# A change to a kernel

A Trainium2 kernel in Tile for eight cores. Each change is traced through the code before it is run; then its result is given, and at the end why.

## The inputs

From the reference program:

~~~python
kernel_name = 'mk_vit_tower_postln_d1_tok_img2048_r4_3fd0f7'
~~~

The reference program's inputs, by name, type and shape, before any split over the cores:

~~~text
x: bfloat16 [16, 256, 64, 2]
L0_tok_log_dt: bfloat16 [256]
L0_tok_log_w_real: bfloat16 [256, 64]
L0_tok_w_imag: bfloat16 [256, 64]
L0_attn_ln_w: bfloat16 [512]
L0_attn_ln_b: bfloat16 [512]
L0_attn_W_in: bfloat16 [512, 1536]
L0_attn_W_out: bfloat16 [512, 512]
L0_ffn_w1: bfloat16 [2048, 512]
L0_ffn_g1: bfloat16 [512]
L0_ffn_w2: bfloat16 [2048, 512]
L0_ffn_g2: bfloat16 [512]
L0_ffn_w3: bfloat16 [512, 2048]
L0_ffn_g3: bfloat16 [2048]
~~~

## The kernel

This version passes the check below.

~~~python
import math
import numpy as np
import concourse.tile as tile
from concourse import bass, mybir
F32 = mybir.dt.float32
BF16 = mybir.dt.bfloat16
F16 = mybir.dt.float16
I16 = mybir.dt.int16
Act = mybir.ActivationFunctionType
Alu = mybir.AluOpType
AX = mybir.AxisListType
GROUPS = [list(range(8))]
ALL = ("core_a", "core_b", "hbm")
MAGIC = float(1.5 * 2**23)
HALF = 1536.0
TWO_PI = 6.283185
def input_shard_spec():
    return {
        "x": (None, ALL, None, None),
        "L0_tok_log_dt": (ALL,),
        "L0_tok_log_w_real": (ALL, None),
        "L0_tok_w_imag": (ALL, None),
        "L0_ffn_w1": (ALL, None),
        "L0_ffn_w2": (ALL, None),
        "L0_ffn_w3": (None, ALL),
    }
def _rope_tables():
    d = np.arange(128) % 32
    inv = np.where(d < 16, 10000.0 ** (-(2.0 * (d // 2)) / 16.0), 0.0)
    ang = inv[:, None] * np.arange(256)[None, :]
    return np.concatenate([np.cos(ang), np.sin(ang)], 1).astype(np.float32)
def _const_blob(bf):
    eye = np.eye(128, dtype=np.float32)
    rot = np.zeros((128, 128), np.float32)
    swap = np.zeros((128, 128), np.float32)
    for f in range(128):
        swap[f ^ 1, f] = 1.0
        if f % 32 < 16:
            if f % 2 == 0:
                rot[f + 1, f] = -1.0
            else:
                rot[f - 1, f] = 1.0
    cols = [eye, 2.0 * eye, -eye, rot, swap, np.ones((128, 128), np.float32), _rope_tables()]
    blob = np.concatenate(cols, 1).astype(bf)
    idh = np.eye(128).astype(np.float16).view(np.uint16).view(bf)
    idh2 = (2.0 * np.eye(128)).astype(np.float16).view(np.uint16).view(bf)
    return np.concatenate([blob, idh, idh2], 1)
def _block_diag(bf):
    m = np.zeros((98, 32, 128), np.float32)
    for r in range(3):
        for h in range(32):
            m[32 * r + h, h] = np.arange(128)
    m[96:] = 1.0
    return m.astype(bf)
def _small_consts():
    sm = np.zeros((128, 48), np.float32)
    sm[0::2, 0] = 1.0
    sm[1::2, 0] = -1.0
    sm[:, 1] = -0.5
    sm[:, 2] = 4e-5
    sm[:, 3] = 1e-5
    sm[:, 4:8] = 128.0 * np.arange(4)
    sm[:, 8:12] = np.arange(4)
    sm[:32, 16:48] = np.eye(32)
    return sm
def kernel(tc: tile.TileContext, ins: dict, outs: list) -> None:
    import ml_dtypes
    from contextlib import ExitStack
    nc = tc.nc
    out = outs[0]
    V, S, P, T = nc.vector, nc.scalar, nc.gpsimd, nc.tensor
    bf = ml_dtypes.bfloat16
    cblob = nc.inline_tensor(_const_blob(bf))
    cbd = nc.inline_tensor(_block_diag(bf))
    csm = nc.inline_tensor(_small_consts())
    phase = np.zeros((2, 2, 128), np.float32)
    phase[0, 1, :] = 192.0
    phase[1, 1, 0::2] = 0.25
    cph = nc.inline_tensor(phase.astype(bf))
    with ExitStack() as ctx:
        const = ctx.enter_context(tc.sbuf_pool(name="const", bufs=1))
        wts = ctx.enter_context(tc.sbuf_pool(name="wts", bufs=1))
        small_p = ctx.enter_context(tc.sbuf_pool(name="small", bufs=1))
        blob = const.tile([128, 6 * 128 + 512 + 256], BF16, name="blob")
        ident, ident2, nident, rot, swap, ones = (blob[:, i * 128 : (i + 1) * 128] for i in range(6))
        rope = [blob[:, 768:1024], blob[:, 1024:1280]]
        idh = blob[:, 1280:1408].bitcast(F16)
        idh2 = blob[:, 1408:1536].bitcast(F16)
        sm = const.tile([128, 48], F32, name="sm")
        mhalf = sm[:, 1:2]
        epsb = sm[:, 2:4]
        wtmp = ExitStack()
        wp = wtmp.enter_context(tc.sbuf_pool(name="wtmp", bufs=1, side="right"))
        ssm = ExitStack()
        sp = ssm.enter_context(tc.sbuf_pool(name="ssm", bufs=1))
        psa = ssm.enter_context(tc.psum_pool(name="psA", bufs=1))
        ldh = sp.tile([96, 1], BF16, name="ldh")
        prm = sp.tile([96, 2, 64], BF16, name="prm")
        bd = sp.tile([98, 32, 128], BF16, name="bd")
        L = sp.tile([98, 2, 64, 2], BF16, name="L")
        xc = sp.tile([128, 4, 128], BF16, name="xc")
        wraw = wp.tile([128, 3, 1024], BF16, name="wraw")
        wabs = wp.tile([128, 1024], BF16, name="wabs")
        w16 = wp.tile([128, 3, 1024], F16, name="w16")
        wT = wp.tile([128, 3, 1024], BF16, name="wT")
        onesf = wp.tile([128, 128], F32, name="onesf")
        P.memset(onesf[:], 1.0)
        thrice = lambda ap: ap.unsqueeze(0).to_broadcast([3, 32, ap.shape[-1]])
        nc.scalar.dma_start(out=ldh[:], in_=thrice(ins["L0_tok_log_dt"][:].unsqueeze(1)))
        nc.sync.dma_start(out=prm[:, 1, :], in_=thrice(ins["L0_tok_w_imag"][:, :]))
        nc.sync.dma_start(out=prm[:, 0, :], in_=thrice(ins["L0_tok_log_w_real"][:, :]))
        nc.scalar.dma_start(out=L[96:98, :, :, :].rearrange("k e n p -> k e (n p)"), in_=cph[:])
        nc.sync.dma_start(out=sm[:], in_=csm[:])
        nc.sync.dma_start(out=bd[:, 0:16], in_=cbd[:, 0:16])
        nc.sync.dma_start(out=bd[:, 16:32], in_=cbd[:, 16:32])
        nc.sync.dma_start(out=xc[:].rearrange("q t j -> q t j"),
                          in_=ins["x"][:, :, :, :].rearrange("(t c) h n p -> (c h) t (n p)", t=4))
        nc.sync.dma_start(out=blob[:], in_=cblob[:])
        for k, (nm, j) in enumerate((("L0_ffn_w1", 2), ("L0_ffn_w2", 2), ("L0_ffn_w3", 4))):
            nc.sync.dma_start(out=wraw[:, k, :].rearrange("p (j d) -> p j d", j=j),
                              in_=ins[nm][:, :].rearrange("(j p) d -> p j d", p=128))
        win = wts.tile([128, 4, 1536], BF16, name="win")
        wout = wts.tile([128, 4, 512], BF16, name="wout")
        lnwb = const.tile([128, 2, 4], BF16, name="lnwb")
        lnwbf = const.tile([128, 2, 4], F32, name="lnwbf")
        g12 = const.tile([128, 2, 512], BF16, name="g12")
        g3 = const.tile([128, 2048], BF16, name="g3")
        nc.sync.dma_start(out=win[:], in_=ins["L0_attn_W_in"][:, :].rearrange("(a p) f -> p a f", p=128))
        nc.sync.dma_start(out=lnwb[:, 0, :], in_=ins["L0_attn_ln_w"][:].rearrange("(a p) -> p a", p=128))
        nc.sync.dma_start(out=lnwb[:, 1, :], in_=ins["L0_attn_ln_b"][:].rearrange("(a p) -> p a", p=128))
        nc.sync.dma_start(out=wout[:], in_=ins["L0_attn_W_out"][:, :].rearrange("(a p) f -> p a f", p=128))
        dth = sp.tile([96, 1], F32, name="dth")
        q4 = sp.tile([96, 4, 64], F32, name="q4")
        S.activation(dth[:], ldh[:], Act.Exp)
        S.activation(q4[:, 2, :], prm[:, 0, :], Act.Exp)
        tn = sp.tile([96, 2, 64], F32, name="tn")
        V.tensor_scalar(tn[:, 0, :], prm[:, 1, :], dth[:, 0:1], 1.0 / (2 * math.pi), op0=Alu.mult, op1=Alu.mult)
        V.tensor_scalar(tn[:, 1, :], tn[:, 0, :], MAGIC, -MAGIC, op0=Alu.add, op1=Alu.add)
        V.tensor_scalar(q4[:, 0, :], q4[:, 2, :], dth[:, 0:1], None, op0=Alu.mult)
        V.tensor_tensor(q4[:, 1, :], tn[:, 0, :], tn[:, 1, :], op=Alu.subtract)
        q4d = sp.tile([32, 4, 64, 2], F32, name="q4d")
        P.tensor_copy(q4[:, 3, :], prm[:, 1, :])
        P.tensor_copy(q4d[:], q4[0:32].unsqueeze(3).to_broadcast([32, 4, 64, 2]))
        hi = sp.tile([96, 2, 64], BF16, name="hi")
        r1 = sp.tile([96, 2, 64], F32, name="r1")
        mid = sp.tile([96, 2, 64], BF16, name="mid")
        r2 = sp.tile([96, 2, 64], F32, name="r2")
        V.tensor_copy(hi[:], q4[:, 0:2, :])
        V.tensor_tensor(r1[:], q4[:, 0:2, :], hi[:], op=Alu.subtract)
        V.tensor_copy(mid[:], r1[:])
        V.tensor_tensor(r2[:], r1[:], mid[:], op=Alu.subtract)
        for r, src in enumerate((hi, r1, r2)):
            rs = slice(32 * r, 32 * r + 32)
            V.tensor_copy(L[rs], src[rs].unsqueeze(3).to_broadcast([32, 2, 64, 2]))
        pb = psa.tile([128, 4, 32], F32, name="pb", tag="tr", bufs=2)
        for k in range(4):
            T.transpose(pb[:, k, :], q4d[:, k].rearrange("h n p -> h (n p)"), sm[:32, 16:48])
        b4 = sp.tile([128, 4, 32], F32, name="b4")
        V.tensor_copy(b4[:], pb[:])
        arn, tr_, wrn, wi = (b4[:, k, :] for k in range(4))
        eA = sp.tile([128, 32], F32, name="eA")
        th = sp.tile([128, 32], F32, name="th")
        am = sp.tile([128, 4, 32], F32, name="am")
        pmag = sp.tile([128, 4, 32], F32, name="pmag")
        inner = lambda ap: ap.unsqueeze(1).to_broadcast([128, 4, 32])
        P.tensor_tensor(am[:], inner(arn), sm[:, 4:8].unsqueeze(2).to_broadcast([128, 4, 32]), op=Alu.mult)
        with tc.high_priority():
            S.activation(eA[:], arn, Act.Exp, scale=-1.0)
            last_exp = S.activation(pmag[:], am[:], Act.Exp, scale=-1.0)
        sh = sp.tile([128, 32], F32, name="sh")
        sth = sp.tile([128, 32], F32, name="sth")
        t128 = sp.tile([128, 2, 32], F32, name="t128")
        V.tensor_scalar(t128[:, 0, :], tr_, 128.0, None, op0=Alu.mult)
        V.tensor_scalar(t128[:, 1, :], t128[:, 0, :], MAGIC, -MAGIC, op0=Alu.add, op1=Alu.add)
        V.tensor_tensor(t128[:, 0, :], t128[:, 0, :], t128[:, 1, :], op=Alu.subtract)
        ya = sp.tile([128, 2, 4, 32], F32, name="ya")
        V.tensor_tensor(ya[:, 0], inner(t128[:, 0, :]), sm[:, 8:12].unsqueeze(2).to_broadcast([128, 4, 32]), op=Alu.mult)
        V.tensor_scalar(ya[:, 1], ya[:, 0], 192.0, None, op0=Alu.add)
        V.tensor_scalar(ya[:, 0], ya[:, 0], 192.25, None, op0=Alu.add)
        pcs = sp.tile([128, 2, 4, 32], F32, name="pcs")
        sn = sp.tile([128, 32, 128], F16, name="sn")
        with tc.issue_after(last_exp.ins):
            S.activation(th[:], arn, Act.Tanh, scale=-0.5)
            S.activation(sh[:], tr_, Act.Sin, scale=TWO_PI / 2)
            S.activation(sth[:], tr_, Act.Sin, scale=TWO_PI)
            S.activation(pcs[:].rearrange("p k a h -> p (k a h)"),
                         ya[:].rearrange("p k a h -> p (k a h)").bitcast(I16)[:, 0::2], Act.Sin, scale=TWO_PI / 65536)
            for q in range(8):
                pe = psa.tile([128, 512], F32, name="pe", tag="pe", bufs=4)
                T.matmul(pe[:], lhsT=L[:, 1].rearrange("k n p -> k (n p)"),
                         rhs=bd[:, 4 * q : 4 * q + 4, :].rearrange("k h b -> k (h b)"), start=True, stop=True)
                last_sin = S.activation(sn[:, 4 * q : 4 * q + 4, :].rearrange("p h b -> p (h b)"),
                                        pe[:].bitcast(I16)[:, 0::2], Act.Sin, scale=TWO_PI / 65536)
        t12 = sp.tile([128, 2, 16, 32], F16, name="t12")
        pt = psa.tile([128, 512], BF16, name="pt", tag="tr", bufs=2)
        for t in range(4):
            T.transpose(pt[:, t * 128 : (t + 1) * 128], xc[:, t, :], ident)
        flat = lambda ap: ap.rearrange("p c h -> p (c h)")
        t1n = sp.tile([128, 512], BF16, name="t1n")
        V.tensor_copy(t1n[:], pt[:])
        P.tensor_copy(flat(t12[:, 0]), t1n[:])
        pt2 = psa.tile([128, 512], F32, name="pt2", tag="tr", bufs=2)
        T.matmul(pt2[:], lhsT=swap, rhs=t1n[:], start=True, stop=True)
        V.tensor_copy(flat(t12[:, 1]), pt2[:])
        G = sp.tile([128, 8, 32], F32, name="G")
        Er, Ei, Gr, Gi, D, tm, tm2, em1 = (G[:, i, :] for i in range(8))
        P.tensor_tensor(D, wrn, wrn, op=Alu.mult)
        P.tensor_tensor(tm2, wi, wi, op=Alu.mult)
        P.tensor_tensor(D, D, tm2, op=Alu.add)
        V.reciprocal(D, D)
        V.scalar_tensor_tensor(em1, eA[:], 1.0, th[:], op0=Alu.add, op1=Alu.mult)
        V.scalar_tensor_tensor(tm, sh[:], 2.0, sh[:], op0=Alu.mult, op1=Alu.mult)
        V.tensor_tensor(Ei, eA[:], sth[:], op=Alu.mult)
        V.tensor_tensor(tm, tm, eA[:], op=Alu.mult)
        V.tensor_tensor(Gr, Ei, wi, op=Alu.mult)
        V.tensor_tensor(Er, em1, tm, op=Alu.subtract)
        V.tensor_tensor(Gi, Ei, wrn, op=Alu.mult)
        V.tensor_tensor(tm, Er, wrn, op=Alu.mult)
        V.tensor_tensor(tm2, Er, wi, op=Alu.mult)
        V.tensor_tensor(Gr, Gr, tm, op=Alu.subtract)
        V.tensor_tensor(Gi, Gi, tm2, op=Alu.add)
        V.scalar_tensor_tensor(Gr, Gr, 2.0, D, op0=Alu.mult, op1=Alu.mult)
        V.scalar_tensor_tensor(Gi, Gi, -2.0, D, op0=Alu.mult, op1=Alu.mult)
        P.tensor_tensor(pcs[:], pcs[:], pmag[:].unsqueeze(1).to_broadcast([128, 2, 4, 32]), op=Alu.mult)
        Wc = sp.tile([128, 2, 4, 32], F32, name="Wc")
        tw = sp.tile([128, 2, 4, 32], F32, name="tw")
        Wb = sp.tile([128, 2, 4, 32], F16, name="Wb")
        Grb, Gib = inner(Gr), inner(Gi)
        P.tensor_tensor(Wc[:, 1], pcs[:, 1], Grb, op=Alu.mult)
        V.tensor_tensor(tw[:, 1], pcs[:, 0], Gib, op=Alu.mult)
        V.tensor_tensor(Wc[:, 0], pcs[:, 0], Grb, op=Alu.mult)
        V.tensor_tensor(tw[:, 0], pcs[:, 1], Gib, op=Alu.mult)
        V.scalar_tensor_tensor(Wb[:, 1], Wc[:, 1], -1.0, tw[:, 1], op0=Alu.mult, op1=Alu.subtract)
        V.tensor_tensor(Wc[:, 0], Wc[:, 0], tw[:, 0], op=Alu.subtract)
        V.tensor_scalar(Wb[:, 0], Wc[:, 0], sm[:, 0:1], None, op0=Alu.mult)
        Z = sp.tile([128, 2, 4, 16, 32], F16, name="Z")
        for a in range(4):
            for w in (1, 0):
                (P if w and a < 2 else V).tensor_tensor(
                    Z[:, w, a], t12[:, w], Wb[:, w, a, :].unsqueeze(1).to_broadcast([128, 16, 32]), op=Alu.mult)
        E = sp.tile([128, 32, 128], F16, name="E")
        mag = sp.tile([128, 32, 128], F16, name="mag")
        send = sp.tile([128, 16, 4, 32], F16, name="send")
        for q in range(8):
            hs = slice(4 * q, 4 * q + 4)
            pm = psa.tile([128, 512], F32, name="pm", tag="pe", bufs=4)
            T.matmul(pm[:], lhsT=L[:, 0].rearrange("k n p -> k (n p)"),
                     rhs=bd[:, hs, :].rearrange("k h b -> k (h b)"), start=True, stop=True)
            with tc.issue_after(last_sin.ins):
                last_mag = S.activation(mag[:, hs, :].rearrange("p h b -> p (h b)"), pm[:], Act.Exp, scale=-1.0)
            V.tensor_tensor(E[:, hs, :], sn[:, hs, :], mag[:, hs, :], op=Alu.mult)
        for q in range(8):
            px = psa.tile([128, 4, 4, 16], F32, name="px", tag="px", bufs=2)
            for hh in range(4):
                h = 4 * q + hh
                for w in range(2):
                    T.matmul(px[:, hh].rearrange("p a c -> p (a c)"), lhsT=E[:, h, :],
                             rhs=Z[:, w, :, :, h].rearrange("p a c -> p (a c)"), start=w == 0, stop=w == 1,
                             skip_group_check=True)
            o_, i_ = send[:, :, :, 4 * q : 4 * q + 4], px[:].rearrange("p h a c -> p c a h")
            if q >= 4 and q % 2 == 0:
                with tc.issue_after(last_mag.ins):
                    S.copy(o_, i_)
            else:
                last_send = V.tensor_copy(o_, i_)
        xg = wts.tile([128, 8, 256], F16, name="xg")
        with tc.collective(replica_groups=GROUPS, shared_outs=[xg[:]], sems=1) as cc:
            (recv,) = cc.sems
            inc = cc.remote_dma_broadcast_einops(
                xg[:], send[:].rearrange("p (s c) a h -> p s (c a h)", s=8), remote_sem=recv,
                rearrange="R P S F -> S P R F")
            cc.wait_inc(recv, inc, acquire=[xg[:]])
        ssm.close()
        wps = ExitStack()
        psw = wps.enter_context(tc.psum_pool(name="psW", bufs=1))
        wsum = wp.tile([128, 3], F32, name="wsum")
        wall = wp.tile([128, 8, 3], F32, name="wall")
        with tc.issue_after(last_send.ins):
            V.tensor_reduce(wsum[:, 2:3], wraw[:, 2, :], axis=AX.X, op=Alu.add, apply_absolute_value=True)
        with tc.issue_after(last_mag.ins):
            for k in range(2):
                S.activation(wabs[:], wraw[:, k, :], Act.Abs, accum_out=wsum[:, k : k + 1])
        with tc.issue_after(last_send.ins):
            V.tensor_copy(lnwbf[:], lnwb[:])
        with tc.collective(replica_groups=GROUPS, shared_outs=[wall[:]], sems=1) as cc:
            (recv,) = cc.sems
            inc = cc.remote_dma_broadcast_einops(wall[:], wsum[:], remote_sem=recv, repeat="R p f -> S p R f")
            cc.wait_inc(recv, inc, acquire=[wall[:]])
        nc.sync.dma_start(out=g12[:, 0, :], in_=ins["L0_ffn_g1"][:].unsqueeze(0).to_broadcast([128, 512]))
        nc.sync.dma_start(out=g12[:, 1, :], in_=ins["L0_ffn_g2"][:].unsqueeze(0).to_broadcast([128, 512]))
        nc.sync.dma_start(out=g3[:], in_=ins["L0_ffn_g3"][:].unsqueeze(0).to_broadcast([128, 2048]))
        wtot = wp.tile([128, 3], F32, name="wtot")
        V.tensor_reduce(wtot[:], wall[:].rearrange("p r k -> p k r"), axis=AX.X, op=Alu.add)
        ps_s = psw.tile([128, 3], F32, name="ps_s", tag="tr", bufs=1)
        T.matmul(ps_s[:], lhsT=onesf[:], rhs=wtot[:], start=True, stop=True)
        smean = small_p.tile([128, 3], F32, name="smean")
        V.tensor_scalar(smean[:], ps_s[:], 1.0 / (2048 * 512), None, op0=Alu.mult)
        thr = small_p.tile([128, 2, 3], F32, name="thr")
        V.tensor_scalar(thr[:, 0, :], smean[:], 1e-8, 2.0 * math.atanh(0.5), op0=Alu.add, op1=Alu.mult)
        V.reciprocal(thr[:, 1, :], thr[:, 0, :])
        wps.close()
        xv = xg[:].rearrange("p r (c a h) -> p r c a h", c=2, a=4)
        qz = ctx.enter_context(tc.sbuf_pool(name="qz", bufs=2, reuse_waits="tile"))
        att = ExitStack()
        ap_ = att.enter_context(tc.sbuf_pool(name="att", bufs=1, reuse_waits="tile"))
        aw = att.enter_context(tc.sbuf_pool(name="attw", bufs=2, reuse_waits="tile"))
        psb = ctx.enter_context(tc.psum_pool(name="psB", bufs=1, reuse_waits="tile"))
        def bank(shape, dt, name):
            return psb.tile(shape, dt, name=name, tag="bank", bufs=8)
        qbd = ap_.tile([128, 4, 2, 2, 4, 128], BF16, name="qbd")
        P.memset(qbd[:].rearrange("p g b c h q -> p (g b c h q)").bitcast(F32), 0.0)
        vt = ap_.tile([128, 4, 16, 33], BF16, name="vt")
        P.memset(vt[:, :, :, 32:33], 1.0)
        xp = ap_.tile([128, 2, 4, 256], F16, name="xp")
        for c in range(2):
            for a in range(4):
                V.tensor_copy(xp[:, c, a, :].rearrange("p (r h) -> p r h", r=8), xv[:, :, c, a, :])
        def x2_into(ps, tt_i, stop):
            c, half = divmod(tt_i, 2)
            for a in range(4):
                T.matmul(ps[:, a * 128 : (a + 1) * 128], lhsT=xp[:, c, a, 128 * half : 128 * half + 128],
                         rhs=idh2, start=(a == 0), stop=stop and a == 3, skip_group_check=True)
        def rstd_of(dst, var, eps, n=1):
            V.tensor_scalar(dst, var, eps, None, op0=Alu.add)
            P.tensor_tensor(dst, dst, mhalf if n == 1 else mhalf.to_broadcast([128, n]), op=Alu.pow)
        xnT = ap_.tile([128, 4, 512], BF16, name="xnT")
        px2s = []
        mv = ap_.tile([128, 4, 4], F32, name="mv")
        for i in range(4):
            px2 = bank([128, 512], F32, "px2")
            x2_into(px2, i, True)
            px2s.append(px2)
            st = aw.tile([128, 6], F32, name="st")
            V.bn_stats(st[:], px2[:])
            V.bn_aggr(mv[:, i, 0:2], st[:])
            if i % 2:
                cs = slice(i - 1, i + 1)
                rstd_of(mv[:, cs, 2], mv[:, cs, 1], 4e-5, 2)
                V.scalar_tensor_tensor(mv[:, cs, 3], mv[:, cs, 0], -1.0, mv[:, cs, 2], op0=Alu.mult, op1=Alu.mult)
        for c in range(2):
            ptr = [bank([128, 2, 256], BF16, f"ptr{a}") for a in range(2)]
            for half in range(2):
                i = 2 * c + half
                xn = aw.tile([128, 512], BF16, name="xn")
                if half == 0:
                    S.activation(xn[:], px2s[i][:], Act.Identity, bias=mv[:, i, 3:4], scale=mv[:, i, 2:3])
                else:
                    V.tensor_scalar(xn[:], px2s[i][:], mv[:, i, 0:1], mv[:, i, 2:3], op0=Alu.subtract, op1=Alu.mult)
                for a in range(4):
                    T.transpose(ptr[a // 2][:, a % 2, half * 128 : half * 128 + 128], xn[:, a * 128 : a * 128 + 128], ident)
            for a in range(4):
                if a % 2:
                    S.activation(xnT[:, a, c * 256 : c * 256 + 256], ptr[a // 2][:, a % 2, :], Act.Identity,
                                 bias=lnwbf[:, 1, a : a + 1], scale=lnwbf[:, 0, a : a + 1])
                else:
                    V.tensor_scalar(xnT[:, a, c * 256 : c * 256 + 256], ptr[a // 2][:, a % 2, :], lnwbf[:, 0, a : a + 1],
                                    lnwbf[:, 1, a : a + 1], op0=Alu.mult, op1=Alu.add)
        for i in range(4):
            pv = bank([128, 512], F32, "pv")
            for a in range(4):
                T.matmul(pv[:], lhsT=xnT[:, a, i * 128 : (i + 1) * 128], rhs=win[:, a, 1024:1536], start=a == 0, stop=a == 3)
            S.copy(vt[:, i, :, 0:32], pv[:].rearrange("p (h d) -> p h d", d=32))
        kk = ap_.tile([128, 4, 512], BF16, name="kk")
        ropeb = [r.unsqueeze(1).to_broadcast([128, 2, 256]) for r in rope]
        two = lambda ap: ap.rearrange("p (b s) -> p b s", b=2)
        def qk_tile(f):
            pq = bank([128, 512], F32, "pq")
            for a in range(4):
                T.matmul(pq[:], lhsT=win[:, a, f * 128 : (f + 1) * 128], rhs=xnT[:, a, :], start=a == 0, stop=a == 3)
            q0 = aw.tile([128, 512], BF16, name="q0")
            S.copy(q0[:], pq[:])
            return lambda: qk_rot(f, q0)
        def qk_rot(f, q0):
            pr = bank([128, 512], F32, "pr")
            T.matmul(pr[:], lhsT=rot, rhs=q0[:], start=True, stop=True)
            q1 = aw.tile([128, 512], BF16, name="q1")
            q2 = aw.tile([128, 512], BF16, name="q2")
            rope_op = P.tensor_tensor(two(q2[:]), two(q0[:]), ropeb[0], op=Alu.mult)
            V.tensor_tensor(two(q1[:]), two(pr[:]), ropeb[1], op=Alu.mult)
            if f >= 4:
                V.tensor_tensor(kk[:, f - 4, :], q1[:], q2[:], op=Alu.add)
            else:
                for h in range(4):
                    rs = slice(32 * h, 32 * h + 32)
                    V.tensor_tensor(qbd[rs, f, :, :, h, :].rearrange("p b c q -> p (b c) q"),
                                    q1[rs, :].rearrange("p (t q) -> p t q", t=4),
                                    q2[rs, :].rearrange("p (t q) -> p t q", t=4), op=Alu.add)
            return rope_op
        ctxq = ap_.tile([128, 4, 512], BF16, name="ctxq")
        sc = 1.0 / math.sqrt(32.0)
        wall3 = wts.tile([128, 8, 3, 1024], BF16, name="wall3")
        w1T, w2T = (wall3[:, :, k, :].rearrange("p r (a f) -> p r a f", a=4) for k in range(2))
        w3T = wall3[:, :, 2, :].rearrange("p r (a f) -> p r a f", a=2)
        def ternary(k):
            V.tensor_scalar(w16[:, k, :], wraw[:, k, :], thr[:, 1, k : k + 1], HALF, op0=Alu.mult, op1=Alu.add)
            V.tensor_scalar(w16[:, k, :], w16[:, k, :], HALF - 1.0, HALF + 1.0, op0=Alu.max, op1=Alu.min)
            pw = bank([128, 1024], F16, "pw")
            nj, na = (2, 4) if k < 2 else (4, 2)
            for a in range(na):
                for j in range(nj):
                    T.transpose(pw[:, (a * nj + j) * 128 : (a * nj + j + 1) * 128],
                                w16[:, k, (j * na + a) * 128 : (j * na + a + 1) * 128], idh)
            S.activation(wT[:, k, :], pw[:], Act.Copy, bias=-HALF)
        units = [(0, g, qc) for g in range(4) for qc in range(2)] + [(1, g, qc) for qc in range(2) for g in range(4)]
        mxs, pTs = {}, {}
        def stage_max(u):
            b, g, qc = units[u]
            mx = aw.tile([128, 4], BF16, name="mx", bufs=3)
            for hp in range(2):
                ps1 = bank([128, 2, 256], F32, "ps1")
                for j in range(2):
                    T.matmul(ps1[:, j, :], lhsT=qbd[:, g, b, qc, 2 * hp + j, :],
                             rhs=kk[:, g, b * 256 : b * 256 + 256], start=True, stop=True)
                V.tensor_reduce(mx[:, 2 * hp : 2 * hp + 2], ps1[:], axis=AX.X, op=Alu.max)
            mxs[u] = mx
        def stage_exp(u):
            b, g, qc = units[u]
            pTs[u] = []
            for kc in range(2):
                ps2 = bank([128, 4, 128], F32, "ps2")
                T.matmul(ps2[:].rearrange("p h q -> p (h q)"),
                         lhsT=kk[:, g, b * 256 + kc * 128 : b * 256 + kc * 128 + 128],
                         rhs=qbd[:, g, b, qc, :, :].rearrange("p h q -> p (h q)"), start=True, stop=False,
                         skip_group_check=True)
                for h in range(4):
                    T.matmul(ps2[:, h, :], lhsT=mxs[u][:, h : h + 1].to_broadcast([128, 128]), rhs=nident,
                             start=False, stop=True, skip_group_check=True)
                p_ = aw.tile([128, 4, 128], BF16, name="pT", bufs=6)
                S.activation(p_[:], ps2[:], Act.Exp, scale=sc)
                pTs[u].append(p_)
        def stage_ctx(u):
            b, g, qc = units[u]
            pc = bank([128, 4, 33], F32, "pc")
            for h in range(4):
                for kc in range(2):
                    T.matmul(pc[:, h, :], lhsT=pTs[u][kc][:, h, :], rhs=vt[:, 2 * b + kc, 4 * g + h, :],
                             start=kc == 0, stop=kc == 1, skip_group_check=True)
            rec = aw.tile([128, 4, 1], F32, name="rec")
            V.reciprocal(rec[:], pc[:, :, 32:33])
            V.tensor_tensor(ctxq[:, 2 * b + qc, g * 128 : (g + 1) * 128].rearrange("p (h d) -> p h d", h=4),
                            pc[:, :, 0:32], rec[:].to_broadcast([128, 4, 32]), op=Alu.mult)
        h1 = wts.tile([128, 4, 512], F32, name="h1")
        mv1 = small_p.tile([128, 4, 4], F32, name="mv1")
        scal = small_p.tile([128, 4, 40], F32, name="scal")
        state = [dict() for _ in range(4)]
        def project(i):
            pt_ = bank([128, 512], BF16, "ptc")
            for g in range(4):
                T.transpose(pt_[:, g * 128 : g * 128 + 128], ctxq[:, i, g * 128 : g * 128 + 128], ident)
            cT = aw.tile([128, 512], BF16, name="cT")
            S.copy(cT[:], pt_[:])
            return lambda: project2(i, cT)
        def project2(i, cT):
            po = bank([128, 512], F32, "po")
            x2_into(po, i, False)
            for g in range(4):
                T.matmul(po[:], lhsT=cT[:, g * 128 : g * 128 + 128], rhs=wout[:, g, :], start=False, stop=g == 3,
                         skip_group_check=True)
            st = aw.tile([128, 6], F32, name="st2")
            V.bn_stats(st[:], po[:])
            V.bn_aggr(mv1[:, i, 0:2], st[:])
            rstd_of(mv1[:, i, 2:3], mv1[:, i, 1:2], 1e-5)
            V.scalar_tensor_tensor(mv1[:, i, 3:4], mv1[:, i, 0:1], -1.0, mv1[:, i, 2:3], op0=Alu.mult, op1=Alu.mult)
            S.activation(h1[:, i, :], po[:], Act.Identity, bias=mv1[:, i, 3:4], scale=mv1[:, i, 2:3])
            col = lambda j, n=1: scal[:, i, j : j + n]
            V.tensor_scalar(col(0), mv1[:, i, 1:2], mv1[:, i, 2:3], mv1[:, i, 2:3], op0=Alu.mult, op1=Alu.mult)
            rstd_of(col(0), col(0), 1e-8)
            hgs = []
            for w in range(2):
                hg = qz.tile([128, 512], F32, name=f"hg{w}", bufs=1)
                P.tensor_tensor(hg[:], h1[:, i, :], g12[:, w, :], op=Alu.mult)
                V.tensor_reduce(col(2 + w), hg[:], axis=AX.X, op=Alu.max, apply_absolute_value=True)
                hgs.append(hg)
            V.tensor_scalar(col(4, 2), col(2, 2), col(0), 1e-4, op0=Alu.mult, op1=Alu.max)
            V.reciprocal(col(6, 2), col(4, 2))
            V.tensor_scalar(col(8, 2), col(6, 2), 127.0, col(0), op0=Alu.mult, op1=Alu.mult)
            V.scalar_tensor_tensor(col(10, 2), col(4, 2), 0.5 / 127.0, atn[:, 0:2], op0=Alu.mult, op1=Alu.mult)
            return lambda: quant_x2(i, hgs)
        def quant_x2(i, hgs):
            col = lambda j, n=1: scal[:, i, j : j + n]
            xqT = []
            for w in range(2):
                xq = qz.tile([128, 512], F16, name=f"xq{w}", bufs=1)
                V.tensor_scalar(xq[:], hgs[w][:], col(8 + w), HALF, op0=Alu.mult, op1=Alu.add)
                pt = bank([128, 512], F16, "ptq")
                for a in range(4):
                    T.transpose(pt[:, a * 128 : a * 128 + 128], xq[:, a * 128 : a * 128 + 128], idh)
                xt = qz.tile([128, 4, 128], BF16, name=f"xt{w}", bufs=4)
                S.activation(xt[:].rearrange("p a t -> p (a t)"), pt[:], Act.Copy, bias=-HALF)
                xqT.append(xt)
            state[i].update(col=col, xqT=xqT)
        lnp = small_p.tile([128, 2, 3], F32, name="lnp")
        S.activation(lnp[:, 0, :], smean[:], Act.Ln, bias=1.0, scale=1.0)
        S.activation(lnp[:, 1, :], smean[:], Act.Ln, bias=1.0, scale=-1.0)
        atn = small_p.tile([128, 3], F32, name="atn")
        V.tensor_tensor(atn[:], lnp[:, 0, :], lnp[:, 1, :], op=Alu.subtract)
        hhs, hg3s, hqs = {}, {}, {}
        def up(i, n):
            col, xqT = state[i]["col"], state[i]["xqT"]
            if n == 0:
                hhs[i] = fw1.tile([128, 2048], BF16, name="hh")
                hg3s[i] = fw1.tile([128, 2048], BF16, name="hg3")
            hh, hg3 = hhs[i], hg3s[i]
            ns = slice(n * 512, n * 512 + 512)
            pab = []
            for w, wt in enumerate((w1T, w2T)):
                p_ = bank([128, 512], F32, f"pu{w}")
                for a in range(4):
                    T.matmul(p_[:], lhsT=xqT[w][:, a, :], rhs=wt[:, 2 * n : 2 * n + 2, a, :], start=a == 0, stop=a == 3)
                pab.append(p_)
            sl = fw1.tile([128, 512], F32, name="sl", bufs=3)
            S.activation(sl[:], pab[0][:], Act.Silu, scale=col(10))
            V.tensor_tensor(hh[:, ns], sl[:], pab[1][:], op=Alu.mult)
            junk = fw1.tile([128, 512], BF16, name="junk", bufs=1)
            S.activation(junk[:], hh[:, ns], Act.Square, accum_out=col(12 + n))
            P.tensor_tensor(hg3[:, ns], hh[:, ns], g3[:, ns], op=Alu.mult)
            V.tensor_reduce(col(16 + n), hg3[:, ns], axis=AX.X, op=Alu.max, apply_absolute_value=True)
        def qk_pair(g):
            rk = qk_tile(4 + g)
            rq = qk_tile(g)
            rk()
            return rq()
        qk_pair(0)
        qk_pair(1)
        rots, proj, quant = {}, {}, {}
        def side(t):
            if t in (0, 2):
                rots["k"] = qk_tile(6 + t // 2)
            if t in (1, 3):
                rots["k"]()
                rots["q"] = qk_tile(2 + t // 2)
                rots["q"]()
            if t in (4, 5, 6):
                ternary(t - 4)
            for i, t0 in ((0, 7), (1, 9), (2, 13)):
                if t == t0:
                    proj[i] = project(i)
                if t == t0 + 1:
                    quant[i] = proj[i]()
                if t == t0 + 4 and i < 2:
                    quant[i]()
        stage_max(0)
        stage_max(1)
        stage_exp(0)
        for t in range(16):
            if t + 2 < 16:
                stage_max(t + 2)
            side(t)
            if t + 1 < 16:
                stage_exp(t + 1)
            stage_ctx(t)
            if t == 6:
                with tc.collective(replica_groups=GROUPS, shared_outs=[wall3[:]], sems=1) as cc:
                    d = wall3[:].rearrange("p r k f -> p r (k f)")
                    inc = cc.remote_dma_broadcast_einops(d, wT[:].rearrange("p k f -> p (k f)"), remote_sem=cc.sems[0],
                                                         repeat="R p f -> S p R f")
                    cc.wait_inc(cc.sems[0], inc, acquire=[wall3[:]])
                wtmp.close()
                fw1 = ctx.enter_context(tc.sbuf_pool(name="fw1", bufs=2, side="right", reuse_waits="tile"))
        up(0, 0)
        proj[3] = project(3)
        up(0, 1)
        quant[3] = proj[3]()
        quant[2]()
        up(0, 2)
        up(0, 3)
        up(1, 0)
        quant[3]()
        hold = P.tensor_copy(scal[:, 3, 39:40], scal[:, 3, 8:9])
        tc.hold_ready_signals(GROUPS, hold.ins)
        att.close()
        fw = ctx.enter_context(tc.sbuf_pool(name="ffw", bufs=2, reuse_waits="tile"))
        og = ctx.enter_context(tc.sbuf_pool(name="og", bufs=1))
        oall = og.tile([128, 8, 4, 512], BF16, name="oall")
        outv = out[:, :, :].rearrange("(r c) (k p) d -> p r (c k) d", r=8, k=2)
        def scales(i):
            col, hg3 = state[i]["col"], hg3s[i]
            V.tensor_reduce(col(20), col(12, 4), axis=AX.X, op=Alu.add)
            V.tensor_reduce(col(21), col(16, 4), axis=AX.X, op=Alu.max)
            V.tensor_tensor(col(22), col(11), col(11), op=Alu.mult)
            V.scalar_tensor_tensor(col(23), col(20), 1.0 / 2048, col(22), op0=Alu.mult, op1=Alu.mult)
            rstd_of(col(23), col(23), 1e-8)
            V.tensor_tensor(col(24), col(23), col(11), op=Alu.mult)
            V.tensor_scalar(col(25), col(21), col(24), 1e-4, op0=Alu.mult, op1=Alu.max)
            V.reciprocal(col(26), col(25))
            V.tensor_scalar(col(27), col(26), 127.0, col(24), op0=Alu.mult, op1=Alu.mult)
            V.scalar_tensor_tensor(col(28), col(25), 0.5 / 127.0, atn[:, 2:3], op0=Alu.mult, op1=Alu.mult)
            hq = fw.tile([128, 2048], F16, name="hq")
            hqs[i] = (hq, fw.tile([128, 16, 128], BF16, name="hqT", bufs=3))
            for u in range(2):
                V.tensor_scalar(hq[:, 1024 * u : 1024 * u + 1024], hg3[:, 1024 * u : 1024 * u + 1024], col(27), HALF,
                                op0=Alu.mult, op1=Alu.add)
        def turn(i, u):
            hq, hqT = hqs[i]
            pt = bank([128, 1024], F16, "pth")
            for k in range(8):
                T.transpose(pt[:, k * 128 : k * 128 + 128], hq[:, (8 * u + k) * 128 : (8 * u + k + 1) * 128], idh)
            S.activation(hqT[:, 8 * u : 8 * u + 8, :].rearrange("p k t -> p (k t)"), pt[:], Act.Copy, bias=-HALF)
        pys = {}
        def down(i, u):
            col, hqT = state[i]["col"], hqs[i][1]
            if u == 0:
                pys[i] = bank([128, 512], F32, "py")
            py = pys[i]
            for k in range(8 * u, 8 * u + 8):
                T.matmul(py[:], lhsT=hqT[:, k, :], rhs=w3T[:, k // 2, k % 2, :], start=k == 0, stop=k == 15)
            if u == 0:
                return
            z = fw.tile([128, 512], F32, name="z")
            V.scalar_tensor_tensor(z[:], py[:], col(28), h1[:, i, :], op0=Alu.mult, op1=Alu.add)
            V.bn_stats(col(29, 6), z[:])
            V.bn_aggr(col(35, 2), col(29, 6))
            rstd_of(col(37), col(36), 1e-5)
            zo = fw.tile([128, 512], BF16, name="zo")
            V.tensor_scalar(zo[:], z[:], col(35), col(37), op0=Alu.subtract, op1=Alu.mult)
            inc = cc.remote_dma_broadcast_einops(oall[:, :, i, :], zo[:], remote_sem=cc.sems[i], repeat="R p f -> S p R f")
            cc.wait_inc(cc.sems[i], inc, acquire=[oall[:, :, i, :]])
            nc.sync.dma_start(out=outv[:, :, i, :], in_=oall[:, :, i, :])
        plan = "S00 U11 U12 T00 T01 U13 S10 D00 D01 U20 U21 T10 T11 U22 U23 S20 U30 U31 T20 T21 U32 U33 S30 "
        plan += "D10 D11 D20 T30 T31 D21 D30 D31"
        step = {"U": up, "S": lambda i, u: scales(i), "T": turn, "D": down}
        with tc.collective(replica_groups=GROUPS, shared_outs=[oall[:, :, i, :] for i in range(4)], sems=4) as cc:
            for p in plan.split():
                step[p[0]](int(p[1]), int(p[2]))
~~~

## The check

Each version is built for the chip and then run in the instruction-level simulator with its race detector on. The run must end, and the outputs must be finite and agree with the reference within bounds. A version can fail by a data race, a semaphore race, a deadlock, NaN or inf, wrong values, a read of memory that it has not written, or a refusal by the build. The simulator fills memory that was never written with NaN and refuses most reads of bytes that still belong to an earlier tile. Tile gives a tile its slot at its first write; tiles of one tag take their slots in the order in which the code first writes them, while other ready work may be reordered; a deadlock over slots is found when the kernel is built.

## Change 1, to the kernel above

~~~diff
--- before.py
+++ after.py
@@ -260,7 +260,7 @@
             o_, i_ = send[:, :, :, 4 * q : 4 * q + 4], px[:].rearrange("p h a c -> p c a h")
             if q >= 4 and q % 2 == 0:
                 with tc.issue_after(last_mag.ins):
-                    S.copy(o_, i_)
+                    last_acopy = S.copy(o_, i_)
             else:
                 last_send = V.tensor_copy(o_, i_)
         xg = wts.tile([128, 8, 256], F16, name="xg")
@@ -271,13 +271,11 @@
                 rearrange="R P S F -> S P R F")
             cc.wait_inc(recv, inc, acquire=[xg[:]])
         ssm.close()
-        wps = ExitStack()
-        psw = wps.enter_context(tc.psum_pool(name="psW", bufs=1))
         wsum = wp.tile([128, 3], F32, name="wsum")
         wall = wp.tile([128, 8, 3], F32, name="wall")
         with tc.issue_after(last_send.ins):
             V.tensor_reduce(wsum[:, 2:3], wraw[:, 2, :], axis=AX.X, op=Alu.add, apply_absolute_value=True)
-        with tc.issue_after(last_mag.ins):
+        with tc.issue_after(last_acopy.ins):
             for k in range(2):
                 S.activation(wabs[:], wraw[:, k, :], Act.Abs, accum_out=wsum[:, k : k + 1])
         with tc.issue_after(last_send.ins):
@@ -289,16 +287,6 @@
         nc.sync.dma_start(out=g12[:, 0, :], in_=ins["L0_ffn_g1"][:].unsqueeze(0).to_broadcast([128, 512]))
         nc.sync.dma_start(out=g12[:, 1, :], in_=ins["L0_ffn_g2"][:].unsqueeze(0).to_broadcast([128, 512]))
         nc.sync.dma_start(out=g3[:], in_=ins["L0_ffn_g3"][:].unsqueeze(0).to_broadcast([128, 2048]))
-        wtot = wp.tile([128, 3], F32, name="wtot")
-        V.tensor_reduce(wtot[:], wall[:].rearrange("p r k -> p k r"), axis=AX.X, op=Alu.add)
-        ps_s = psw.tile([128, 3], F32, name="ps_s", tag="tr", bufs=1)
-        T.matmul(ps_s[:], lhsT=onesf[:], rhs=wtot[:], start=True, stop=True)
-        smean = small_p.tile([128, 3], F32, name="smean")
-        V.tensor_scalar(smean[:], ps_s[:], 1.0 / (2048 * 512), None, op0=Alu.mult)
-        thr = small_p.tile([128, 2, 3], F32, name="thr")
-        V.tensor_scalar(thr[:, 0, :], smean[:], 1e-8, 2.0 * math.atanh(0.5), op0=Alu.add, op1=Alu.mult)
-        V.reciprocal(thr[:, 1, :], thr[:, 0, :])
-        wps.close()
         xv = xg[:].rearrange("p r (c a h) -> p r c a h", c=2, a=4)
         qz = ctx.enter_context(tc.sbuf_pool(name="qz", bufs=2, reuse_waits="tile"))
         att = ExitStack()
@@ -314,15 +302,14 @@
         xp = ap_.tile([128, 2, 4, 256], F16, name="xp")
         for c in range(2):
             for a in range(4):
-                V.tensor_copy(xp[:, c, a, :].rearrange("p (r h) -> p r h", r=8), xv[:, :, c, a, :])
+                (S.copy if c else V.tensor_copy)(xp[:, c, a, :].rearrange("p (r h) -> p r h", r=8), xv[:, :, c, a, :])
         def x2_into(ps, tt_i, stop):
             c, half = divmod(tt_i, 2)
             for a in range(4):
                 T.matmul(ps[:, a * 128 : (a + 1) * 128], lhsT=xp[:, c, a, 128 * half : 128 * half + 128],
                          rhs=idh2, start=(a == 0), stop=stop and a == 3, skip_group_check=True)
         def rstd_of(dst, var, eps, n=1):
-            V.tensor_scalar(dst, var, eps, None, op0=Alu.add)
-            P.tensor_tensor(dst, dst, mhalf if n == 1 else mhalf.to_broadcast([128, n]), op=Alu.pow)
+            P.scalar_tensor_tensor(dst, var, eps, mhalf if n == 1 else mhalf.to_broadcast([128, n]), op0=Alu.add, op1=Alu.pow)
         xnT = ap_.tile([128, 4, 512], BF16, name="xnT")
         px2s = []
         mv = ap_.tile([128, 4, 4], F32, name="mv")
@@ -355,11 +342,6 @@
                 else:
                     V.tensor_scalar(xnT[:, a, c * 256 : c * 256 + 256], ptr[a // 2][:, a % 2, :], lnwbf[:, 0, a : a + 1],
                                     lnwbf[:, 1, a : a + 1], op0=Alu.mult, op1=Alu.add)
-        for i in range(4):
-            pv = bank([128, 512], F32, "pv")
-            for a in range(4):
-                T.matmul(pv[:], lhsT=xnT[:, a, i * 128 : (i + 1) * 128], rhs=win[:, a, 1024:1536], start=a == 0, stop=a == 3)
-            S.copy(vt[:, i, :, 0:32], pv[:].rearrange("p (h d) -> p h d", d=32))
         kk = ap_.tile([128, 4, 512], BF16, name="kk")
         ropeb = [r.unsqueeze(1).to_broadcast([128, 2, 256]) for r in rope]
         two = lambda ap: ap.rearrange("p (b s) -> p b s", b=2)
@@ -375,17 +357,16 @@
             T.matmul(pr[:], lhsT=rot, rhs=q0[:], start=True, stop=True)
             q1 = aw.tile([128, 512], BF16, name="q1")
             q2 = aw.tile([128, 512], BF16, name="q2")
-            rope_op = P.tensor_tensor(two(q2[:]), two(q0[:]), ropeb[0], op=Alu.mult)
+            (V if f % 4 < 2 else P).tensor_tensor(two(q2[:]), two(q0[:]), ropeb[0], op=Alu.mult)
             V.tensor_tensor(two(q1[:]), two(pr[:]), ropeb[1], op=Alu.mult)
             if f >= 4:
-                V.tensor_tensor(kk[:, f - 4, :], q1[:], q2[:], op=Alu.add)
+                (V if f < 6 else P).tensor_tensor(kk[:, f - 4, :], q1[:], q2[:], op=Alu.add)
             else:
                 for h in range(4):
                     rs = slice(32 * h, 32 * h + 32)
-                    V.tensor_tensor(qbd[rs, f, :, :, h, :].rearrange("p b c q -> p (b c) q"),
+                    (P if f >= 2 and h == 3 else V).tensor_tensor(qbd[rs, f, :, :, h, :].rearrange("p b c q -> p (b c) q"),
                                     q1[rs, :].rearrange("p (t q) -> p t q", t=4),
                                     q2[rs, :].rearrange("p (t q) -> p t q", t=4), op=Alu.add)
-            return rope_op
         ctxq = ap_.tile([128, 4, 512], BF16, name="ctxq")
         sc = 1.0 / math.sqrt(32.0)
         wall3 = wts.tile([128, 8, 3, 1024], BF16, name="wall3")
@@ -489,11 +470,6 @@
                 S.activation(xt[:].rearrange("p a t -> p (a t)"), pt[:], Act.Copy, bias=-HALF)
                 xqT.append(xt)
             state[i].update(col=col, xqT=xqT)
-        lnp = small_p.tile([128, 2, 3], F32, name="lnp")
-        S.activation(lnp[:, 0, :], smean[:], Act.Ln, bias=1.0, scale=1.0)
-        S.activation(lnp[:, 1, :], smean[:], Act.Ln, bias=1.0, scale=-1.0)
-        atn = small_p.tile([128, 3], F32, name="atn")
-        V.tensor_tensor(atn[:], lnp[:, 0, :], lnp[:, 1, :], op=Alu.subtract)
         hhs, hg3s, hqs = {}, {}, {}
         def up(i, n):
             col, xqT = state[i]["col"], state[i]["xqT"]
@@ -520,8 +496,31 @@
             rq = qk_tile(g)
             rk()
             return rq()
+        def v_tile(i):
+            pv = bank([128, 512], F32, "pv")
+            for a in range(4):
+                T.matmul(pv[:], lhsT=xnT[:, a, i * 128 : (i + 1) * 128], rhs=win[:, a, 1024:1536], start=a == 0, stop=a == 3)
+            S.copy(vt[:, i, :, 0:32], pv[:].rearrange("p (h d) -> p h d", d=32))
+        v_tile(0)
+        v_tile(1)
         qk_pair(0)
+        v_tile(2)
+        v_tile(3)
         qk_pair(1)
+        wtot = wp.tile([128, 3], F32, name="wtot")
+        V.tensor_reduce(wtot[:], wall[:].rearrange("p r k -> p k r"), axis=AX.X, op=Alu.add)
+        ps_s = bank([128, 3], F32, "ps_s")
+        T.matmul(ps_s[:], lhsT=onesf[:], rhs=wtot[:], start=True, stop=True)
+        smean = small_p.tile([128, 3], F32, name="smean")
+        V.tensor_scalar(smean[:], ps_s[:], 1.0 / (2048 * 512), None, op0=Alu.mult)
+        thr = small_p.tile([128, 2, 3], F32, name="thr")
+        V.tensor_scalar(thr[:, 0, :], smean[:], 1e-8, 2.0 * math.atanh(0.5), op0=Alu.add, op1=Alu.mult)
+        V.reciprocal(thr[:, 1, :], thr[:, 0, :])
+        lnp = small_p.tile([128, 2, 3], F32, name="lnp")
+        S.activation(lnp[:, 0, :], smean[:], Act.Ln, bias=1.0, scale=1.0)
+        S.activation(lnp[:, 1, :], smean[:], Act.Ln, bias=1.0, scale=-1.0)
+        atn = small_p.tile([128, 3], F32, name="atn")
+        V.tensor_tensor(atn[:], lnp[:, 0, :], lnp[:, 1, :], op=Alu.subtract)
         rots, proj, quant = {}, {}, {}
         def side(t):
             if t in (0, 2):
~~~

### Trace

1. The hunks in order.
 - `last_acopy = S.copy(o_, i_)` names the ScalarE evacuation of `px`.
 - The `psw` pool (PSUM) is dropped, and the two Abs activations move from behind `last_mag` to behind `last_acopy`.
 - The block `wtot`, `ps_s`, `smean`, `thr` and `wps.close()` is removed here.
 - The `xp` copies for c=1 move to ScalarE.
 - `rstd_of` becomes one `P.scalar_tensor_tensor`, where it was a V add and a P pow.
 - The `pv` loop is removed from its old place.
 - In `qk_rot`, `q2`, the `kk` add and one `qbd` quarter change engine, and `return rope_op` goes.
 - `lnp` and `atn` are removed from before `up`.
 - `v_tile` is added and interleaved with `qk_pair`; the `wtot` to `atn` chain returns after `qk_pair(1)`, with `ps_s` in tag "bank".

2. `last_acopy`: is it bound before use? The condition is `q >= 4 and q % 2 == 0`. q=0..3 take V, q=4 binds, q=5 takes V, q=6 binds last, q=7 sets `last_send`. Both are ScalarE instructions, as the Abs ones are, so the edge stays on one engine. The q=6 copy needs `px` from matmuls on `E` and `Z`, none of which reads `wabs` or `wsum`. The edge cannot form a cycle. The Abs pair still reads `wraw[:, 0]` and `wraw[:, 1]`, loaded by DMA, and writes `wsum[:, 0:1]` and `wsum[:, 1:2]`; the V reduce writes `wsum[:, 2:3]`. All three columns are written before the send.

3. PSUM pools. psA holds tag tr 2, pe 4, px 2, which is 8 banks. It is closed by `ssm.close()`. Formerly psW took one bank and closed before psB opened. Now psB's 8 "bank" slots lie directly over psA's 8. Could `px2` be written while a `px` bank is still being read? `px2` reads `xp`, which reads `xg`, which arrives after the send, and the send reads what the last `px` copies wrote. Locally the data order already covers all the `px` banks. The pe banks were read by the Sin and Exp activations feeding `E`, and the tr banks feed `b4`, `t1n` and `t12`, all upstream of `send`. So even without the pool's own release waits, every psA reader precedes the first psB matmul. Bank reuse is closed by `acquire=[xg[:]]`.

4. Banks in psB. Allocations: `px2` ×4 are 1 to 4, `ptr0`, `ptr1` for c=0 are 5, 6, and c=1 gives 7, 8. `v_tile(0)` is 9 and needs a bank released, likely that of `px2` 0, whose reader is `xn` for i=0. `v_tile(1)` is 10. `qk_pair(0)`: pq, pq, pr, pr are 11 to 14. `v_tile(2)`, `v_tile(3)` are 15, 16. `qk_pair(1)` is 17 to 20, and `ps_s` is 21. Every one has a reader that needs no later bank: `S.copy` for pv, `S.copy` to q0 for pq, V mult for pr, V scale for `ps_s`. Then `stage_max(0)` takes 22, 23. A [128, 3] F32 tile is 12 bytes, inside one 2 KiB bank.

5. Could waiting on `ps_s` hang? It needs `wtot`, which needs `wall` from all eight cores, each sending `wsum`. `wsum` depends only on `wraw` and instructions before the attention part. No core's `wsum` needs a psB bank. The chain runs one way, so the wait ends. The removed block carried no explicit wait; `cc.wait_inc(recv, inc, acquire=[wall[:]])` remains where it was, before the moved reader.

6. Moved names. `wtot` sits in `wp`, which stays open until `wtmp.close()` at t == 6; `w16` and `wT` in the same pool are also first written after `att` opens. `onesf` in `wp` is written by `P.memset` at the start. `smean`, `thr`, `lnp`, `atn` are in `small_p`, which never closes early. Readers: `ternary` uses `thr` first at t=4, and `project2` uses `atn` first at t=8 through `proj[0]()`. Both closures are called after the assignments. `v_tile` reads `xnT`, `win`, all written earlier. No name is undefined.

7. `vt`: the first reader is `stage_ctx(0)` on `vt[:, 0, ...]` and `vt[:, 1, ...]`; all four tiles are filled before the t loop. Columns 0:32 come from `S.copy`, column 32 from the memset. Units with b=1 read 2 and 3, also filled.

8. `xp` by ScalarE: c=1, a=0..3, source `xv[:, :, 1, a, :]` is [128, 8, 32] F16 in SBUF, destination the same count. ScalarE may read and write SBUF, and F16 values survive the F16 to F16 copy exactly. Tiles i=2, 3 read the c=1 half, ordered by the tile's tracked writes.

9. `rstd_of`: formula is (var + eps) pow mhalf, with mhalf = -0.5 from `sm[:, 1] = -0.5`. That matches the former two operations, including operand order. Shapes: `mv[:, cs, 2]` and `mv[:, cs, 1]` are [128, 2], mhalf broadcast to [128, 2]; the scalar calls are [128, 1] throughout. For `rstd_of(col(0), col(0), 1e-8)` the input and output are the same bytes at the same index, harmless element by element. All operands are in SBUF F32: `mv`, `mv1`, `scal`, so the rule that GpSimd cannot reach PSUM (the Trainium skill, PSUM) is kept. Is the two-op instruction accepted on GpSimd? Pow was already executed there as a tensor_tensor op, and V already uses this instruction form elsewhere; the Trainium skill does not say whether this form is refused on GpSimd. This remains the open risk.

10. `qk_rot` engines. For f=2,3: `q2` by P, `q1` by V from `pr` in PSUM, then h=0..2 by V and h=3 by P on partitions 96:128. P reads `q1`, `q2` in SBUF, never `pr`. For f=6,7: P adds into `kk`. For f=0,1,4,5: V does all. The Trainium skill (GPSIMD Engine Reference) warns that a later Pool instruction reading partitions another core wrote needs a wait. Here P's reads of `q2` at 96:128 match cores 6 and 7, which also wrote them, and cross-engine reads of `q1` get tracked dependencies. V's inputs `q1[rs]`, `q2[rs]` start in the same quadrant. The h=3 slice's earlier memset of `qbd` is by P, same partitions.

11. Does anything use the lost return value? `qk_pair` now returns None, and its two calls drop it; `rots["q"]()` drops it too. With `q0`, `q1`, `q2` at bufs=2, the f=4 and f=0 tiles fit in two slots, and the next pair waits for V and P readers that need nothing from it.

12. Forecast. Orders, slots and values all close. The riskiest new access is psB laid directly on psA's banks, closed by the `xg` acquire that lies behind every psA reader; the residual doubt is whether `P.scalar_tensor_tensor` with pow is accepted by the build. The version is expected to pass.

Verdict before the run: it passes the check (chance of passing: 83 in 100).

### Result

The version was refused by the build.

~~~text
ValueError: I-457: Engine Pool is invalid for TensorScalarPtr instruction. Must be DVE. A scalar_tensor_tensor runs only on the Vector engine (DVE), and the compiler refuses the program. Use nc.vector.scalar_tensor_tensor
~~~

## Trying a fix

Steps 9 and 12 named this as the open risk. I-457 refuses a `scalar_tensor_tensor` on Pool, and `rstd_of` issues the only one, with `P`. The add and the pow have to be two instructions again, the pow staying on `P` in its accepted `tensor_tensor` form.

~~~diff
--- before.py
+++ after.py
@@ -310,5 +310,6 @@
                          rhs=idh2, start=(a == 0), stop=stop and a == 3, skip_group_check=True)
         def rstd_of(dst, var, eps, n=1):
-            P.scalar_tensor_tensor(dst, var, eps, mhalf if n == 1 else mhalf.to_broadcast([128, n]), op0=Alu.add, op1=Alu.pow)
+            V.tensor_scalar(dst, var, eps, None, op0=Alu.add)
+            P.tensor_tensor(dst, dst, mhalf if n == 1 else mhalf.to_broadcast([128, n]), op=Alu.pow)
         xnT = ap_.tile([128, 4, 512], BF16, name="xnT")
         px2s = []
~~~

The two restored lines are the pair that the passing version ran, so the refusal goes and the value stays (var + eps) to the power -0.5. No tile or slot is added. A second fault may have been hidden, since the build stopped here: the moved `ps_s` chain inside the open `wp` and `psB` pools, or the reordered Abs pair. The remaining Pool calls are `tensor_tensor`, `tensor_copy` and `memset`, which were accepted before. A pass is likely. Chance of passing: 83 in 100.

The patched version passed the check.

The run confirms that splitting `rstd_of` clears the refusal and that the rest of change 1, as patched, passes the check; the patched version was not run on a chip. The patch cures the fault and adds no order beyond the two-instruction form. It gives up one part of the change, the power and its add as a single Pool instruction. The code shows no other `scalar_tensor_tensor` on `P` to mend.

## Why change 1 failed

The deciding rule comes from the build's message: a `scalar_tensor_tensor` runs only on the Vector engine. Operands, shapes and order play no part. What protected these lines before the change was the split in `rstd_of`: the add was a `V.tensor_scalar` and the power a `P.tensor_tensor`, while each `scalar_tensor_tensor` of the kernel was issued on `V`.

The trace in hindsight. Step 9 met the line and let it through. It wrote "Pow was already executed there as a tensor_tensor op, and V already uses this instruction form elsewhere". The first fact concerns another instruction and the second another engine; neither shows the fused form legal on `P`. The step named the open risk, yet step 12 repeated it as "residual doubt" and ranked the version a pass.

The printed code gave a warning, though no proof: before the change every `scalar_tensor_tensor` is on `V`, while `P` carries only `tensor_tensor`, `tensor_copy` and `memset`, and the power stood as a separate `P` instruction after a `V` add.

Step 4 numbers the banks correctly: six allocations precede the c=1 pair at 7 and 8, `pv` of `v_tile(0)` is the ninth and likely reuses the slot of the first `px2`, and `ps_s` is the 21st. It names only `xn` as reader of that `px2`; `V.bn_stats` reads it too, and also needs no later bank.

Step 12 calls psB on psA's banks a new access, and step 3's "Now" suggests the same. Both pools took all eight banks before the change too; new is only that the one bank which psW held in between now also passes directly from psA to psB.

Step 10 is wrong about the cores. In a Pool compute instruction the Q7 cores are counted from the operand's start partition. The h=3 add starts at partition 96, so cores 0 and 1 run it, while the `q2` product and the `qbd` memset start at 0 and have cores 6 and 7 write partitions 96 to 127. The same-core argument therefore does not show those accesses ordered. This had no part in the refusal.

Step 11's slot claim is sound, but for f=4 and f=0 the readers of `q0`, `q1` and `q2` are V and, for `q0`, also the TensorE matmul with `rot`; P reads none of them.

To carry over. When a change moves or fuses operations onto GpSimd, check that this exact instruction is allowed on that engine; the same ALU operation in another instruction there, or the same instruction on the Vector engine, does not show it.
